# A change to a kernel

A Trainium2 kernel in Tile. Each change is traced through the code before it is run; then its result is given, and at the end why.

## The inputs

From the reference program:

~~~python
kernel_name = 'mk_gnn_resnorm_d1_gnn_r8_6c7342'
_drawn_inputs = setup_inputs
def setup_inputs(seed: int=0):
    np.random.seed(seed)
    _w = jnp.asarray
    def _rec_inputs():
        import jax
        import jax.numpy as jnp
        _gk = jax.random.key(seed)
        x = -0.0005121 + 1.001 * jax.random.normal(jax.random.fold_in(_gk, 1), (12500, 64), jnp.float32)
        _s = jax.random.randint(jax.random.fold_in(_gk, 2), (100000,), 0, 12500, jnp.int32)
        _d = jax.random.randint(jax.random.fold_in(_gk, 3), (100000,), 0, 12500, jnp.int32)
        _loop = jnp.arange(12500, dtype=jnp.int32)
        src = jnp.concatenate([_s, _d, _loop])
        dst = jnp.concatenate([_d, _s, _loop])
        _o = jnp.argsort(dst, stable=True)
        src = src[_o]
        dst = dst[_o]
        edge_attr_32 = 0.000216709 + 1.00012 * jax.random.normal(jax.random.fold_in(_gk, 12), (212500, 32), jnp.float32)
        return (x, src, dst, edge_attr_32)
    x, src, dst, edge_attr_32 = _rec_inputs()
    def _L0_gnn_setup():
        import jax, jax.numpy as jnp
        import numpy as np
        N_NODES = 6250
        N_EDGES = 100000
        D_NODE = 64
        D_EDGE = 32
        D_HID = 128
        def _mlp(x, W1, b1, W2, b2):
            return jax.nn.relu(x @ W1 + b1) @ W2 + b2
        key = jax.random.key(seed)
        ks = jax.random.split(key, 12)
        inp = {'nodes': jax.random.normal(ks[0], (N_NODES, D_NODE), dtype=jnp.float32), 'row': jax.random.randint(ks[1], (N_EDGES,), 0, N_NODES, dtype=jnp.int32), 'col': jax.random.randint(ks[2], (N_EDGES,), 0, N_NODES, dtype=jnp.int32), 'edge_features': jax.random.normal(ks[3], (N_EDGES, D_EDGE), dtype=jnp.float32)}
        d_in_msg = 2 * D_NODE + D_EDGE
        inp['mW1'] = jax.random.normal(ks[4], (d_in_msg, D_HID), dtype=jnp.float32) / np.sqrt(d_in_msg)
        inp['mb1'] = jnp.zeros((D_HID,), dtype=jnp.float32)
        inp['mW2'] = jax.random.normal(ks[5], (D_HID, D_NODE), dtype=jnp.float32) / np.sqrt(D_HID)
        inp['mb2'] = jnp.zeros((D_NODE,), dtype=jnp.float32)
        d_in_upd = 2 * D_NODE
        inp['uW1'] = jax.random.normal(ks[6], (d_in_upd, D_HID), dtype=jnp.float32) / np.sqrt(d_in_upd)
        inp['ub1'] = jnp.zeros((D_HID,), dtype=jnp.float32)
        inp['uW2'] = jax.random.normal(ks[7], (D_HID, D_NODE), dtype=jnp.float32) / np.sqrt(D_HID)
        inp['ub2'] = jnp.zeros((D_NODE,), dtype=jnp.float32)
        return inp
    _L0_gnn_all = _L0_gnn_setup()
    _L0_gnn_in = {k: v for k, v in _L0_gnn_all.items() if k in ('mW1', 'mb1', 'mW2', 'mb2', 'uW1', 'ub1', 'uW2', 'ub2')}
    del _L0_gnn_all
    return {'x': x, 'src': src, 'dst': dst, 'edge_attr_32': edge_attr_32, 'L0_gnn_mW1': _L0_gnn_in['mW1'], 'L0_gnn_mb1': _L0_gnn_in['mb1'], 'L0_gnn_mW2': _L0_gnn_in['mW2'], 'L0_gnn_mb2': _L0_gnn_in['mb2'], 'L0_gnn_uW1': _L0_gnn_in['uW1'], 'L0_gnn_ub1': _L0_gnn_in['ub1'], 'L0_gnn_uW2': _L0_gnn_in['uW2'], 'L0_gnn_ub2': _L0_gnn_in['ub2']}
def setup_inputs(seed=0):
    import zlib
    import numpy as np
    out = dict(_drawn_inputs(seed))
    spreads = {'L0_gnn_mb1': (0.0, 0.1),
     'L0_gnn_mb2': (0.0, 0.1),
     'L0_gnn_ub1': (0.0, 0.437),
     'L0_gnn_ub2': (0.0, 0.358)}
    factors = {}
    for name, (base, spread) in spreads.items():
        noise = np.random.default_rng([zlib.crc32(name.encode()), seed]).standard_normal(out[name].shape)
        drawn = base * np.exp(spread * noise) if base else spread * noise
        out[name] = jnp.asarray(drawn.astype(out[name].dtype))
    for name, factor in factors.items():
        out[name] = (out[name] * factor).astype(out[name].dtype)
    return out
~~~

## The kernel

This version passes the check below.

~~~python
from contextlib import ExitStack
import numpy as np
import concourse.bass as bass
import concourse.tile as tile
from concourse import mybir
from concourse.masks import make_identity
from concourse._compat import with_exitstack
F32 = mybir.dt.float32
BF16 = mybir.dt.bfloat16
I32 = mybir.dt.int32
U8 = mybir.dt.uint8
AF = mybir.ActivationFunctionType
ALU = mybir.AluOpType
ET = mybir.EngineType
PSUM = bass.MemoryType.PSUM
DRAM = bass.MemoryType.DRAM
P = 128
N = 12500
E = 212500
D = 64
DE = 32
H = 128
EPS = 1e-5
W = 32
TG = 3
GE = TG * P
G = (E + GE - 1) // GE
SB = 4
AHEAD = 16
RING = AHEAD + 4
BLOCKS = 3
NW = 2 * SB
COUNT = 96
NH = 3
NT = (E + P - 1) // P
NP = N + 44
CH = 512
NEAR_NODES = 1024
BITS = 16
LIMITS = (0, 12, 18)
SHORT = 10
LEAD = 6
TIMES = 4
BEGIN = 18
CHECKED = 8
VCOLS = (12, 8)
ACOLS = (12, 12)
COLS = sum(VCOLS + ACOLS)
SPAN = 8
def tiles_of(g):
    n = min(GE, E - g * GE)
    return [min(P, n - j * P) for j in range((n + P - 1) // P)]
def plan():
    import math
    def least(g):
        q = min(1.0, g * GE / E)
        return g * GE * N / E - 6.0 * math.sqrt((E - N) * q * (1 - q)) * N / E - 6
    chunks, b = [], 0
    for e in [c * CH for c in range(1, N // CH + 1)] + [N]:
        n = e - b
        chunks.append((b, *((P, n // P) if n % P == 0 else (n // 2, 2)),
                       next((g for g in range(G) if least(g) >= e), G)))
        b = e
    return chunks
PLAN = plan()
TABLE = [(b, min(4, (NP - b) // P)) for b in range(0, NP, CH)]
FIRST_FREE = 6 + len(TABLE) - 1
COPIED = []
while BEGIN - (-P * (len(COPIED) + 1) // COLS) < G - SHORT:
    COPIED.append(BEGIN - (-P * (len(COPIED) + 1) // COLS))
class Own:
    def __init__(self, nc, ctx):
        def on(name, *shape, of=nc.sbuf_tensor):
            return ctx.enter_context(of(name, list(shape), F32)).ap()
        self.s = [on(f"own_s{i}", P, TG, D + W) for i in range(RING)]
        self.st = [on(f"own_st{i}", P, SB * GE) for i in range(BLOCKS)]
        self.wm = [on(f"own_wm{i}", P, H) for i in range(NW)]
        self.h = [on(f"own_h{i}", P, TG, H) for i in range(NH)]
        self.ident = on("own_ident", P, P)
        self.one = on("own_one", P, 1)
        self.at = (nc.sbuf_base + 31) // 32 * 32
        self.xc = on("own_xc", P, NP)
        self.agg = on("own_agg", P, NP)
        self.ps = [[on(f"own_ps{i}{k}", P, 512, of=nc.psum_tensor) for k in range(3)]
                   for i in range(2)]
@with_exitstack
def ordered(ctx: ExitStack, tc: tile.TileContext, a, own, ok):
    nc = tc.nc
    x, out = a["x"], a["out"]
    const = ctx.enter_context(tc.tile_pool(name="const", bufs=1))
    dram = ctx.enter_context(tc.tile_pool(name="dram", bufs=1, space=DRAM))
    rowp = ctx.enter_context(tc.tile_pool(name="rows", bufs=2))
    iop = ctx.enter_context(tc.tile_pool(name="iota_ps", bufs=1, space=PSUM))
    ups = ctx.enter_context(tc.tile_pool(name="upd_ps", bufs=1, space=PSUM))
    ixp = ctx.enter_context(tc.tile_pool(name="index", bufs=2))
    early = ctx.enter_context(ExitStack())
    temp = early.enter_context(tc.tile_pool(name="temp", bufs=1))
    ident, wm = own.ident, own.wm
    xc, agg = own.xc, own.agg
    xc_bytes = xc.bitcast(U8)
    src_sb = const.tile([P, NT], I32, name="src_sb")
    first = 16 * TG
    nc.sync.dma_start(src_sb[:, :first], a["src"][:, :first])
    loads, places_by, copy_by, relu_by, sums_by, wm_by, turn_by = ({} for _ in range(7))
    efs_by, hidden_by = {}, {}
    columned = set(COPIED)
    def after(first, *others):
        tc.declare_no_dep(first.ins, group="quiet", reason="waits for the last of a step")
        for i in others:
            tc.add_manual_dep(
                first.ins, i.ins.name,
                mybir.DependencyInfo(mybir.DependencyClass.Sync, mybir.DependencyReason.DATA),
                reason="the kernel's own rings",
            )
        return first
    before = {}
    def ordered_by_steps(i):
        engine = i.ins.engine
        tc.declare_no_dep(i.ins, group="features", keep=before.get(engine, []),
                          reason="TensorE's step has read what the last turn of the ring wrote")
        tc.add_to_no_dep_group("features", i.ins)
        before[engine] = [i.ins]
        return i
    def gather(g):
        s = own.s[g % RING]
        loads[g] = [
            nc.gpsimd.indirect_dma_start(
                out=s[:p, j, :D], out_offset=None, in_=x[:, :],
                in_offset=bass.IndirectOffsetOnAxis(
                    ap=src_sb[:p, g * TG + j : g * TG + j + 1], axis=0),
            )
            for j, p in enumerate(tiles_of(g)) if j or g not in columned
        ]
        for i in loads[g]:
            after(i, *([turn_by[g - RING]] if g >= RING else []))
    iota_i = const.tile([P, W], F32, name="iota_i")
    nc.gpsimd.iota(iota_i, pattern=[[1, W]], base=0, channel_multiplier=0,
                   allow_small_or_imprecise_dtypes=True)
    ident_t = const.tile([P, P], F32, name="ident_t")
    make_identity(nc, ident_t)
    for g in range(AHEAD):
        gather(g)
    ones = const.tile([P, P], F32, name="ones")
    nc.vector.memset(ones, 1.0)
    eps = const.tile([P, 1], F32, name="eps")
    nc.vector.memset(eps, EPS)
    zero = const.tile([P, NP // P], F32, name="zero")
    nc.vector.memset(zero, 0.0)
    nc.vector.tensor_copy(ident, ident_t)
    nc.vector.memset(own.one, 1.0)
    iota = iop.tile([P, W], F32, name="iota")
    nc.vector.tensor_copy(iota, iota_i)
    nc.vector.memset(xc[:, N:], 0.0)
    first_i = temp.tile([P, G], I32, name="first_i")
    nc.sync.dma_start(first_i, a["firsts"].to_broadcast([P, G]))
    dlc_i = temp.tile([P, G * TG], I32, name="dlc_i")
    nc.sync.dma_start(dlc_i, a["dst_cols"])
    def rest(n0, n1):
        nc.scalar.activation(xc[D : D + W, n0:n1],
                             ident[D : D + W, D : D + 1].to_broadcast([W, n1 - n0]), AF.Copy)
    nc.sync.dma_start(xc[COUNT : COUNT + 1, :].rearrange("o (p n) -> o p n", p=P), zero)
    w1b = const.tile([D + 1, H], F32, name="w1b")
    nc.scalar.dma_start(w1b[:D, :], a["mW1"][D : 2 * D, :])
    nc.scalar.dma_start(w1b[D :, :], a["mb1"][None, :])
    nc.scalar.dma_start(xc[:D, :NEAR_NODES], a["xT"][:, :NEAR_NODES])
    rest(0, NEAR_NODES)
    wm_loads = [
        [nc.sync.dma_start(t[:D, :], a["mW1"][:D, :]),
         nc.sync.dma_start(t[D + W :, :], a["mW1"][2 * D :, :])] for t in wm
    ]
    def bit(k):
        nodes = [NEAR_NODES + (N - NEAR_NODES) * i // BITS for i in (k, k + 1)]
        tiles = [first + (NT - first) * i // BITS for i in (k, k + 1)]
        nc.sync.dma_start(src_sb[:, slice(*tiles)], a["src"][:, slice(*tiles)])
        nc.sync.dma_start(xc[:D, slice(*nodes)], a["xT"][:, slice(*nodes)])
    halves = [(0, G // 2), (G // 2, G)]
    firsts_f = [own.ps[0][k][:, : g1 - g0] for k, (g0, g1) in enumerate(halves)]
    for f, (g0, g1) in zip(firsts_f, halves):
        nc.vector.tensor_copy(f, first_i[:, g0:g1])
    high = temp.tile([1, G], F32, name="high")
    nc.vector.memset(high, float(N - 1))
    for g0, g1 in zip(LIMITS, [*LIMITS[1:], FIRST_FREE]):
        nc.vector.memset(high[:, g0:g1], float(CH * (1 + max(1, g0 - 6)) - W))
    start_f = temp.tile([1, G], F32, name="start_f")
    for f, (g0, g1) in zip(firsts_f, halves):
        nc.vector.tensor_scalar(start_f[:, g0:g1], f[0:1, :], 0.0, None, ALU.max)
    nc.vector.tensor_tensor(start_f, start_f, high, ALU.min)
    start_i = const.tile([1, G], I32, name="start_i")
    nc.vector.tensor_copy(start_i, start_f)
    dlc = const.tile([P, G * TG], F32, name="dlc")
    nc.vector.tensor_copy(dlc, dlc_i)
    for f, (g0, g1) in zip(firsts_f, halves):
        part = dlc[:, g0 * TG : g1 * TG].rearrange("p (g j) -> p g j", j=TG)
        nc.vector.tensor_tensor(
            part, part, f.unsqueeze(2).to_broadcast([P, g1 - g0, TG]), ALU.subtract)
    w2t = const.tile([D, H], F32, name="w2t")
    nc.scalar.dma_start(w2t, a["mW2T"])
    b2 = const.tile([D, 1], F32, name="b2")
    nc.scalar.dma_start(b2, a["mb2"][:, None])
    u1s = const.tile([D, H], F32, name="u1s")
    nc.scalar.dma_start(u1s, a["uW1"][D:, :])
    ux = const.tile([COUNT + 1, H], F32, name="ux")
    nc.vector.memset(ux, 0.0)
    nc.scalar.dma_start(ux[:D, :], a["uW1"][:D, :])
    nc.scalar.dma_start(ux[D : D + 1, :], a["ub1"][None, :])
    u2 = const.tile([H, D], F32, name="u2")
    nc.scalar.dma_start(u2, a["uW2"])
    same = const.tile([D + 1, D], F32, name="same")
    nc.vector.tensor_copy(same[:D], ident_t[:D, :D])
    nc.scalar.dma_start(same[D :, :], a["ub2"][None, :])
    nc.scalar.activation(agg.rearrange("p (a b) -> p a b", a=P),
                         zero.unsqueeze(1).to_broadcast([P, P, NP // P]), AF.Copy)
    rest(NEAR_NODES, NP)
    wc = const.tile([H, H], F32, name="wc")
    starts, rows_at, indices, columns_by = {}, {}, {}, {}
    by_dst = dram.tile([NP, H], F32, name="by_dst")
    written = []
    up = None
    def combined():
        wps = ups.tile([H, CH], F32, name="u_ps").rearrange("p (n h) -> p n h", n=4)
        nc.tensor.matmul(wps[:, 0], w2t, u1s, start=True, stop=True)
        nc.tensor.matmul(wps[0:1, 1], b2, u1s, start=True, stop=True)
        nc.vector.tensor_copy(wc, wps[:, 0])
        nc.vector.tensor_copy(ux[COUNT : COUNT + 1, :], wps[0:1, 1])
    def ordered_edges():
        off = temp.tile([P, G * TG], F32, name="off")
        valid = temp.tile([P, 2], F32, name="valid")
        nc.vector.tensor_scalar(off, dlc, 0.0, 0.0, ALU.is_ge, ALU.add, accum_out=valid[:, 0:1])
        nc.vector.tensor_scalar(off, dlc, W - 1.0, 0.0, ALU.is_le, ALU.add, accum_out=valid[:, 1:2])
        low = temp.tile([1, G], F32, name="low")
        opens = [0, *(closes for *_, closes in PLAN)]
        for (base, *_), g0, g1 in zip([*PLAN, (N,)], opens, [*opens[1:], G]):
            if g0 < g1:
                nc.vector.memset(low[:, g0:g1], float(base))
        wrong = temp.tile([1, 2, G], F32, name="wrong")
        nwrong = temp.tile([1, 1], F32, name="nwrong")
        first_f = temp.tile([1, G], F32, name="first_f")
        nc.vector.tensor_copy(first_f, first_i[0:1, :])
        nc.vector.tensor_tensor(wrong[:, 0], first_f, low, ALU.is_lt)
        nc.vector.tensor_tensor(wrong[:, 1], first_f, high, ALU.is_gt)
        nc.vector.tensor_reduce(nwrong, wrong, mybir.AxisListType.XY, ALU.add)
        vps = ups.tile([H, CH], F32, name="u_ps")
        for i in range(2):
            nc.tensor.matmul(vps[0:1, 0:1], ones[:, 0:1], valid[:, i : i + 1], start=i == 0,
                             stop=i == 1)
        nv = temp.tile([1, 1], F32, name="nv")
        nc.vector.tensor_tensor(nv, vps[0:1, 0:1], nwrong, ALU.subtract)
        nc.vector.tensor_scalar(ok, nv, float(E + P * G * TG), None, ALU.is_equal)
    def inputs(b):
        if b * SB >= G:
            return
        c0, c1 = b * SB * GE, min(E, (b + 1) * SB * GE)
        efs_by[b] = nc.sync.dma_start(own.st[b % BLOCKS][D + W :, : c1 - c0], a["efT"][:, c0:c1])
        after(efs_by[b], *([hidden_by[(b - BLOCKS + 1) * SB - 1]] if b >= BLOCKS else []))
    def columns(g):
        t, c = own.st[g // SB % BLOCKS], (g % SB) * GE
        return t, c, sum(tiles_of(g))
    def places(b):
        g, n = b * SB, min(SB, G - b * SB)
        if n <= 0:
            return
        _, v = nc.values_load_multi_w_load_instructions(
            start_i[0:1, g : g + n], engines=[ET.DVE], min_val=0, max_val=N - 1,
            skip_runtime_bounds_check_because="they were clamped to the nodes on the chip",
        )
        for i in range(n):
            starts[g + i] = v[i]
    def projected(c):
        base, n = TABLE[c]
        ps = ups.tile([H, CH], F32, name="u_ps").rearrange("p (n h) -> p n h", n=4)
        for j in range(n):
            nc.tensor.matmul(ps[:, j], xc[: D + 1, base + j * P :][:, :P], w1b,
                             start=True, stop=True)
        t = rowp.tile([P, 4, H], F32, name="t")
        nc.scalar.activation(t[:, :n], ps[:, :n], AF.Copy)
        written.append(after(nc.sync.dma_start(
            by_dst[base : base + n * P, :].rearrange("(n p) h -> p n h", n=n), t[:, :n])))
    def window(g):
        if g >= G:
            return
        if g % SB == 0:
            n = min(SB, G - g)
            _, v = nc.values_load_multi_w_load_instructions(
                start_i[0:1, g : g + n], engines=[ET.SP], min_val=0, max_val=N - 1,
                skip_runtime_bounds_check_because="they were clamped to the nodes on the chip",
            )
            rows_at.update(zip(range(g, g + n), v))
        wm_by[g] = nc.sync.dma_start(wm[g % NW][D : D + W, :],
                                     by_dst[bass.ds(rows_at.pop(g), W), :])
        after(wm_by[g], *written, *([hidden_by[g - NW]] if g >= NW else []))
        written.clear()
    def onehot(g):
        if g >= G:
            return
        places_by[g] = nc.vector.tensor_tensor(
            own.s[g % RING][:, :, D:], iota.unsqueeze(1).to_broadcast([P, TG, W]),
            dlc[:, g * TG : (g + 1) * TG].unsqueeze(2).to_broadcast([P, TG, W]), ALU.is_equal,
        )
        after(places_by[g], *([sums_by[g - RING]] if g >= RING else []))
    def turn(g, ps):
        s = own.s[g % RING]
        xt = ps[0][: D + W, :GE]
        did = [
            nc.tensor.transpose(xt[:, j * P : j * P + p], s[:p, j, :], ident[:p, :p])
            for j, p in enumerate(tiles_of(g))
        ]
        def copy(step):
            t, c, n = columns(g)
            turn_by[g] = step
            whole = [(slice(D + W), slice(n))]
            apart = [(slice(D, D + W), slice(P)), (slice(D + W), slice(P, n))]
            copies = [
                ordered_by_steps(
                    after(nc.scalar.activation(t[r, c : c + n][:, m], xt[r, m], AF.Copy), step))
                for r, m in (apart if g in columned else whole)
            ]
            if g >= BLOCKS * SB:
                after(copies[0], hidden_by[g - BLOCKS * SB])
            copy_by[g] = copies
            return copies
        return did, [*loads.pop(g), places_by[g]], copy
    def hidden(g, ps):
        t, c, n = columns(g)
        sizes = tiles_of(g)
        pre = ps[1][:, : TG * H].rearrange("p (j h) -> p j h", h=H)
        did = [
            nc.tensor.matmul(pre[:p, j, :], t[:, c + j * P : c + j * P + p], wm[g % NW],
                             start=True, stop=True)
            for j, p in enumerate(sizes)
        ]
        needs = [*copy_by[g], *columns_by.get(g, {}).values(), wm_by[g], efs_by[g // SB],
                 *(wm_loads[g] if g < NW else ())]
        def relu(step):
            hidden_by[g] = step
            h = own.h[g % NH]
            if len(set(sizes)) == 1:
                relu_by[g] = [nc.vector.tensor_scalar(h, pre, 0.0, None, ALU.max)]
            else:
                relu_by[g] = [nc.vector.tensor_scalar(h[:p, j, :], pre[:p, j, :], 0.0, None, ALU.max)
                              for j, p in enumerate(sizes)]
            for i in relu_by[g]:
                after(i, step, *([sums_by[g - NH]] if g >= NH else []))
            return relu_by[g]
        return did, needs, relu
    def sums(g, ps):
        h, s = own.h[g % NH], own.s[g % RING]
        sizes = tiles_of(g)
        sg = ps[2][:, : TIMES * W].rearrange("p (t w) -> p t w", w=W)
        counted = ps[2][0:1, TIMES * W :][:, :W]
        did = []
        for j, p in enumerate(sizes):
            did.append(nc.tensor.matmul(
                sg, h[:p, j, :],
                s[:p, j, D:].unsqueeze(1).to_broadcast([p, TIMES, W]),
                start=j == 0, stop=j == len(sizes) - 1))
        for j, p in enumerate(sizes):
            did.append(nc.tensor.matmul(counted, own.one[:p], s[:p, j, D:],
                                        start=j == 0, stop=j == len(sizes) - 1))
        def add(step):
            sums_by[g] = step
            at = bass.ds(starts.pop(g), W)
            count = xc[COUNT : COUNT + 1, at]
            if between:
                between.pop()()
            a = after(nc.vector.tensor_tensor(agg[:, at], sg[:, 0, :], agg[:, at], ALU.add), step)
            return [a, after(nc.vector.tensor_tensor(count, counted, count, ALU.add), step)]
        return did, [*relu_by[g], *copy_by[g]], add
    def update(base, p, n):
        rows, q = slice(base, base + p * n), p * n
        def inner():
            u_ps = ups.tile([H, CH], F32, name="u_ps")
            nc.tensor.matmul(u_ps[:, :q], wc, agg[:, rows], start=True, stop=False)
            nc.tensor.matmul(u_ps[:, :q], ux, xc[: COUNT + 1, rows], start=False, stop=True)
            return u_ps
        def relu(u_ps):
            u = up.tile([H, CH], F32, name="u")
            nc.scalar.activation(u[:, :q], u_ps[:, :q], AF.Relu)
            return u
        def outer(u):
            y = ups.tile([H, CH], F32, name="u_ps")[:, : 4 * D].rearrange("p (n d) -> p n d", n=4)
            for k in range(n):
                at = k * p
                nc.tensor.matmul(y[:p, k], xc[: D + 1, base + at : base + at + p], same,
                                 start=True, stop=False)
                nc.tensor.matmul(y[:p, k], u[:, at : at + p], u2, start=False, stop=True)
            return y
        def stats(y):
            parts = up.tile([P, 4, nc.vector.BN_STATS_DIM], F32, name="stats")
            mv = up.tile([P, 4, nc.vector.BN_AGGR_DIM], F32, name="mv")
            for k in range(n):
                nc.vector.bn_stats(parts[:p, k], y[:p, k])
                nc.vector.bn_aggr(mv[:p, k], parts[:p, k])
            return y, mv
        def root(ym):
            y, mv = ym
            rstd = up.tile([P, 4], F32, name="rstd")
            nc.scalar.activation(rstd[:p, :n], mv[:p, :n, 1], AF.Sqrt, bias=eps[:p])
            return y, mv, rstd
        def scaled(ymr):
            y, mv, rstd = ymr
            nc.vector.reciprocal(rstd[:p, :n], rstd[:p, :n])
            o = up.tile([P, 4, D], F32, name="o")
            for k in range(n):
                nc.vector.tensor_scalar(
                    o[:p, k], y[:p, k], mv[:p, k, 0:1], rstd[:p, k : k + 1],
                    ALU.subtract, ALU.mult,
                )
            queue = nc.scalar if base + q == N else nc.sync
            queue.dma_start(out[rows, :].rearrange("(n p) d -> p n d", p=p), o[:p, :n])
        return [inner, relu, outer, stats, root, scaled]
    def indexes(i):
        n = min(SPAN * COLS, P * len(COPIED) - i * SPAN * COLS)
        if n > 0:
            indices[i] = ixp.tile([1, SPAN * COLS], I32, name="index")
            nc.sync.dma_start(indices[i][:, :n], a["src_copied"][:, i * SPAN * COLS :][:, :n])
    def addresses(i):
        if i in indices:
            t = indices[i][:, : min(SPAN * COLS, P * len(COPIED) - i * SPAN * COLS)]
            nc.vector.tensor_scalar(t, t, 4.0, float(own.at), ALU.mult, ALU.add)
    def registers(k, *parts):
        i, n = divmod(k - BEGIN, SPAN)
        if i < 0:
            return
        all_parts = [*((ET.DVE, c) for c in VCOLS), *((ET.Activation, c) for c in ACOLS)]
        for part in parts:
            engine, count = all_parts[part]
            c0 = (k - BEGIN) * COLS + sum(c for _, c in all_parts[:part])
            count = min(count, P * len(COPIED) - c0)
            if count <= 0:
                return
            b = c0 - i * SPAN * COLS
            _, v = nc.values_load_multi_w_load_instructions(
                indices[i][0:1, b : b + count], engines=[engine],
                min_val=own.at, max_val=own.at + 4 * (N - 1),
                skip_runtime_bounds_check_because="a source is one of the nodes",
            )
            held[part] = engine, c0, v
    def fetch(*parts):
        for part in parts:
            engine, c0, v = held.pop(part, (None, 0, ()))
            for q, at in enumerate(v, c0):
                g, c = COPIED[q // P], q % P
                t, first_c, _ = columns(g)
                o = t.bitcast(U8)[:D, 4 * (first_c + c) : 4 * (first_c + c + 1)]
                x_at = xc_bytes[:D, bass.ds(at - own.at, 4)]
                by = columns_by.setdefault(g, {})
                new = engine not in by
                if engine == ET.DVE:
                    by[engine] = nc.vector.tensor_copy(o, x_at)
                else:
                    by[engine] = nc.scalar.activation(o, x_at, AF.Copy)
                ordered_by_steps(after(by[engine],
                                       *([hidden_by[g - BLOCKS * SB]] if new else [])))
    waiting = [(closes, update(base, p, n)) for base, p, n, closes in PLAN]
    now = []
    def step_update(g):
        nonlocal now
        if not now and waiting and waiting[0][0] <= g:
            steps = waiting.pop(0)[1]
            now = [steps[0](), *steps[1:]]
        elif now:
            got = now[1](now[0])
            now = [got, *now[2:]] if len(now) > 2 else []
    users = {part: [[], []] for part in (turn, hidden, sums)}
    def step(*work):
        parts, used = [], []
        for part, g in work:
            ps, old = own.ps[g % 2], users[part][g % 2]
            parts.append((part, g, *part(g, ps)))
            used += old
        did = [i for p in parts for i in p[2]]
        after(did[0], *used, *(i for p in parts for i in p[3]))
        for i in did[:-1]:
            tc.no_tile_sem_insts.add(i.ins.name)
            tc.add_to_no_dep_group("quiet", i.ins)
        for g in [g for part, g, *_ in parts if part is sums]:
            step_update(g)
        for part, g, _, _, follow in parts:
            users[part][g % 2] = follow(did[-1])
    inputs(0)
    inputs(1)
    for g in range(LEAD):
        onehot(g)
    places(0)
    projected(0)
    projected(1)
    for g in range(SB):
        window(g)
    indexes(0)
    made = summed = 0
    between, held = [], {}
    for k in range(G):
        if k < BITS:
            bit(k)
        if 1 < k < len(TABLE):
            projected(k)
        if k == CHECKED:
            addresses(0)
            combined()
            ordered_edges()
            early.close()
            up = ctx.enter_context(tc.tile_pool(name="upd", bufs=2))
        if k % SB == 2:
            inputs(k // SB + 2)
        if k % SB == 1:
            places(k // SB + 1)
        if k < G - SHORT:
            between.append(lambda: registers(k, 0))
            step((turn, k), *([(hidden, k - 2)] if k > 1 else []),
                 *([(sums, k - 4)] if k > 3 else []))
            made, summed = max(0, k - 1), max(0, k - 3)
            if between:
                between.pop()()
            fetch(0)
        else:
            step((turn, k))
            for _ in range(2):
                if summed < made:
                    step((sums, summed))
                    summed += 1
            for _ in range(2):
                if made <= k:
                    step((hidden, made))
                    made += 1
        window(k + SB)
        onehot(k + LEAD)
        if k < G - SHORT:
            for part in range(1, len(VCOLS + ACOLS)):
                registers(k, part)
                fetch(part)
            if k >= BEGIN and (k - BEGIN) % SPAN == 0:
                indexes((k - BEGIN) // SPAN + 1)
            if k >= BEGIN and (k - BEGIN) % SPAN == SPAN - 2:
                addresses((k - BEGIN) // SPAN + 1)
        if k + AHEAD < G:
            gather(k + AHEAD)
    while summed < G:
        step((sums, summed))
        summed += 1
    while now or waiting:
        step_update(G)
R = 4
FULL = E // (P * R)
TAIL = E - FULL * R * P
LOAD = 4
NEAR = 3
ROWS = (N + P + P - 1) // P * P
SUMS = H + 1
CHUNKS = [(c * P * R, P, R) for c in range(N // (P * R))]
REST = N - len(CHUNKS) * P * R
CHUNKS.append((N - REST, REST // 2, 2))
assert REST % 2 == 0 and REST // 2 <= P and 0 < TAIL < P
@with_exitstack
def unordered(ctx: ExitStack, tc: tile.TileContext, a, own):
    nc = tc.nc
    x, out, src, dst = a["x"], a["out"], a["src"], a["dst_cols"]
    mW1, mb1, uW1 = a["mW1"], a["mb1"], a["uW1"]
    const = ctx.enter_context(tc.tile_pool(name="zconst", bufs=1))
    dram = ctx.enter_context(tc.tile_pool(name="zdram", bufs=1, space=DRAM))
    NF = FULL * R
    src_sb, dst_sb = (own.agg[:, i * (NF + 1) : (i + 1) * (NF + 1)].bitcast(I32) for i in (0, 1))
    nc.sync.dma_start(src_sb, src)
    nc.scalar.dma_start(dst_sb, dst[:, : NF + 1])
    w1ab = const.tile([D + 1, 2, H], F32, name="w1ab")
    nc.sync.dma_start(w1ab[:D], mW1[0 : 2 * D, :].rearrange("(s k) h -> k s h", s=2))
    nc.vector.memset(w1ab[D : D + 1, 0, :], 0.0)
    nc.sync.dma_start(w1ab[D : D + 1, 1, :], mb1[None, :])
    w1c = const.tile([DE, H], F32, name="w1c")
    nc.sync.dma_start(w1c, mW1[2 * D :, :])
    w2 = const.tile([H, D], F32, name="w2")
    nc.sync.dma_start(w2, a["mW2"])
    b2 = const.tile([1, D], F32, name="zb2")
    nc.sync.dma_start(b2, a["mb2"][None, :])
    u1 = const.tile([D, 2, H], F32, name="u1")
    nc.sync.dma_start(u1, uW1.rearrange("(s k) h -> k s h", s=2))
    u1b = const.tile([H, 1], F32, name="u1b")
    nc.sync.dma_start(u1b, a["ub1"][:, None])
    u2 = const.tile([H, D], F32, name="zu2")
    nc.sync.dma_start(u2, a["uW2"])
    u2b = const.tile([1, D], F32, name="zu2b")
    nc.sync.dma_start(u2b, a["ub2"][None, :])
    xT_sb = own.xc[: D + 1, :N]
    nc.vector.memset(xT_sb[D : D + 1, :], 1.0)
    nc.scalar.dma_start(xT_sb[:D, :], a["xT"])
    ident = const.tile([P, P], F32, name="zident")
    make_identity(nc, ident)
    ones = const.tile([P, P], F32, name="zones")
    nc.vector.memset(ones, 1.0)
    eps = const.tile([P, 1], F32, name="zeps")
    nc.vector.memset(eps, EPS)
    before = const.tile([P, P], F32, name="before")
    nc.gpsimd.affine_select(
        before, ones, pattern=[[-1, P]], base=0, channel_multiplier=1,
        compare_op=ALU.is_gt, fill=0.0,
    )
    spare = const.tile([P, 1], F32, name="spare")
    nc.gpsimd.iota(spare, pattern=[[0, 1]], base=N, channel_multiplier=1,
                   allow_small_or_imprecise_dtypes=True)
    dst_f, away = (own.agg[:, i * (NF + 1) : (i + 1) * (NF + 1)] for i in (2, 3))
    nc.vector.tensor_copy(dst_f, dst_sb)
    nc.vector.tensor_scalar(away, dst_f, -1.0, spare, ALU.mult, ALU.add)
    tables = [dram.tile([ROWS, SUMS], F32, name=f"sums{r}") for r in range(R)]
    per = ROWS // P
    part = per // 3
    assert part * 3 == per
    with tc.tile_pool(name="zero", bufs=1) as zp:
        zero = zp.tile([P, part * SUMS], F32, name="zzero")
        nc.vector.memset(zero, 0.0)
        for t in tables:
            flat = t.rearrange("(p a) w -> p (a w)", p=P)
            for k in range(3):
                nc.sync.dma_start(flat[:, k * part * SUMS : (k + 1) * part * SUMS], zero)
    by_src = dram.tile([N, H], F32, name="by_src")
    by_dst = dram.tile([N, H], F32, name="zby_dst")
    with tc.tile_pool(name="nodes", bufs=3) as np_, tc.tile_pool(
        name="znodes_ps", bufs=1, space=PSUM
    ) as nps:
        for base, p, n in CHUNKS:
            s = np_.tile([P, R, H], F32, name="za")
            d = np_.tile([P, R, H], F32, name="zb")
            ps = nps.tile([P, R, 2, H], F32, name="zps")
            for k in range(n):
                nc.tensor.matmul(
                    ps[:p, k].rearrange("p s h -> p (s h)"), xT_sb[:, base + k : base + p * n : n],
                    w1ab.rearrange("k s h -> k (s h)"), start=True, stop=True,
                )
            nc.vector.tensor_copy(s[:p, :n], ps[:p, :n, 0, :])
            nc.scalar.activation(d[:p, :n], ps[:p, :n, 1, :], AF.Copy)
            rows = slice(base, base + p * n)
            nc.sync.dma_start(by_src[rows, :].rearrange("(p n) h -> p n h", p=p), s[:p, :n])
            nc.scalar.dma_start(by_dst[rows, :].rearrange("(p n) h -> p n h", p=p), d[:p, :n])
    with tc.tile_pool(name="zef", bufs=3) as efp, tc.tile_pool(
        name="zedge", bufs=3
    ) as ep, tc.tile_pool(name="zedge_ps", bufs=2, space=PSUM) as eps_:
        ef_tiles = {}
        gathered = {}
        span = LOAD * R * P
        def load(b):
            c0, c1 = b * span, min(E, (b + 1) * span)
            if c0 < c1:
                t = efp.tile([DE, span], F32, name="ef_t")
                nc.sync.dma_start(t[:, : c1 - c0], a["efT"][:, c0:c1])
                ef_tiles[b] = t
        def tiles(g):
            return (R, P) if g < FULL else (1, TAIL)
        def gather(g):
            m, p = tiles(g)
            at = 4 * (NF + 1) + g % (NEAR + 2) * 2 * R * H
            s, d = (own.agg[:, at + i * R * H :][:, : R * H].rearrange("p (r h) -> p r h", h=H)
                    for i in (0, 1))
            for j in range(m):
                t = g * R + j
                for o, table, idx in ((s, by_src, src_sb), (d, by_dst, dst_sb)):
                    nc.gpsimd.indirect_dma_start(
                        out=o[:p, j, :], out_offset=None, in_=table[:, :],
                        in_offset=bass.IndirectOffsetOnAxis(ap=idx[:p, t : t + 1], axis=0),
                    )
            gathered[g] = s, d
        def edges(g):
            m, p = tiles(g)
            t0 = g * R
            row = eps_.tile([P, R, P], F32, name="row", tag="zps")
            same = ep.tile([P, R, P], F32, name="same")
            sums = ep.tile([P, R, SUMS], F32, name="sums")
            earlier = ep.tile([P, R], F32, name="earlier")
            unused = ep.tile([P, P], F32, name="unused")
            rows_to = ep.tile([P, R], I32, name="rows_to")
            go = ep.tile([P, R], F32, name="go")
            for j in range(m):
                nc.tensor.transpose(
                    row[:p, j, :p], dst_f[:p, t0 + j : t0 + j + 1].to_broadcast([p, p]),
                    ident[:p, :p],
                )
            for j in range(m):
                col = dst_f[:p, t0 + j : t0 + j + 1]
                nc.vector.scalar_tensor_tensor(
                    same[:p, j, :p], row[:p, j, :p], col, ones[:p, :p],
                    op0=ALU.is_equal, op1=ALU.mult, accum_out=sums[:p, j, H:SUMS],
                )
                nc.vector.scalar_tensor_tensor(
                    unused[:p, :p], row[:p, j, :p], col, before[:p, :p],
                    op0=ALU.is_equal, op1=ALU.mult, accum_out=earlier[:p, j : j + 1],
                )
            nc.vector.scalar_tensor_tensor(
                go[:p, :m], earlier[:p, :m], 0.0, away[:p, t0 : t0 + m],
                op0=ALU.is_gt, op1=ALU.mult,
            )
            nc.vector.tensor_tensor(rows_to[:p, :m], go[:p, :m], dst_f[:p, t0 : t0 + m], ALU.add)
            hp = eps_.tile([P, R, H], F32, name="hp", tag="zps")
            t = ef_tiles[g // LOAD]
            for j in range(m):
                c = (g % LOAD) * R * P + j * P
                nc.tensor.matmul(hp[:p, j, :], t[:, c : c + p], w1c, start=True, stop=True)
            s, d = gathered.pop(g)
            pre = ep.tile([P, R, H], F32, name="zpre")
            nc.vector.tensor_tensor(pre[:p, :m], hp[:p, :m], s[:p, :m], ALU.add)
            nc.vector.tensor_tensor(pre[:p, :m], pre[:p, :m], d[:p, :m], ALU.add)
            h = ep.tile([P, R, H], F32, name="zh")
            nc.scalar.activation(h[:p, :m], pre[:p, :m], AF.Relu)
            sp = eps_.tile([P, R, H], F32, name="sp", tag="zps")
            for j in range(m):
                nc.tensor.matmul(sp[:p, j, :], same[:p, j, :p], h[:p, j, :], start=True, stop=True)
            nc.scalar.activation(sums[:p, :m, :H], sp[:p, :m], AF.Copy)
            for j in range(m):
                nc.gpsimd.indirect_dma_start(
                    out=tables[j][:, :],
                    out_offset=bass.IndirectOffsetOnAxis(ap=rows_to[:p, j : j + 1], axis=0),
                    in_=sums[:p, j, :], in_offset=None, compute_op=ALU.add,
                )
        load(0)
        load(1)
        for g in range(NEAR):
            gather(g)
        for g in range(FULL + 1):
            if g % LOAD == 0:
                load(g // LOAD + 2)
            if g + NEAR <= FULL:
                gather(g + NEAR)
            edges(g)
    with tc.tile_pool(name="zupd", bufs=2) as up, tc.tile_pool(
        name="zupd_in", bufs=2
    ) as ip, tc.tile_pool(name="zupd_ps", bufs=2, space=PSUM) as ups:
        for base, p, n in CHUNKS:
            rows = slice(base, base + p * n)
            q = p * n
            tab = ip.tile([P, R, R, SUMS], F32, name="tab")
            for r in range(R):
                eng = nc.sync if r % 2 else nc.scalar
                eng.dma_start(
                    tab[:p, r, :n], tables[r][rows, :].rearrange("(p n) w -> p n w", p=p)
                )
            xin = ip.tile([P, R, D], F32, name="zxin")
            nc.sync.dma_start(xin[:p, :n], x[rows, :].rearrange("(p n) d -> p n d", p=p))
            nc.vector.tensor_tensor(tab[:p, 0, :n], tab[:p, 0, :n], tab[:p, 1, :n], ALU.add)
            nc.vector.tensor_tensor(tab[:p, 2, :n], tab[:p, 2, :n], tab[:p, 3, :n], ALU.add)
            nc.vector.tensor_tensor(tab[:p, 0, :n], tab[:p, 0, :n], tab[:p, 2, :n], ALU.add)
            hT_ps = ups.tile([H, P * R], F32, name="hT_ps", tag="zps")
            cT_ps = ups.tile([1, P * R], F32, name="cT_ps", tag="zps")
            for k in range(n):
                nc.tensor.transpose(hT_ps[:, k * p : (k + 1) * p], tab[:p, 0, k, :H], ident[:p, :p])
                nc.tensor.transpose(cT_ps[:, k * p : (k + 1) * p], tab[:p, 0, k, H:SUMS],
                                    ident[:p, :p])
            hT = up.tile([H, P * R], F32, name="hT")
            nc.scalar.activation(hT[:, :q], hT_ps[:, :q], AF.Copy)
            cT = up.tile([1, P * R], F32, name="cT")
            nc.vector.tensor_copy(cT[:, :q], cT_ps[:, :q])
            ag_ps = ups.tile([D, P * R], F32, name="ag_ps", tag="zps")
            nc.tensor.matmul(ag_ps[:, :q], w2, hT[:, :q], start=True, stop=False)
            nc.tensor.matmul(ag_ps[:, :q], b2, cT[:, :q], start=False, stop=True)
            ag = up.tile([D, P * R], F32, name="ag")
            nc.vector.tensor_copy(ag[:, :q], ag_ps[:, :q])
            xk = up.tile([D, P * R], F32, name="xk")
            for k in range(n):
                nc.vector.tensor_copy(xk[:, k * p : (k + 1) * p],
                                      xT_sb[:D, base + k : base + q : n])
            u_ps = ups.tile([H, P * R], F32, name="zu_ps", tag="zps")
            nc.tensor.matmul(u_ps[:, :q], u1[:, 0, :], xk[:, :q], start=True, stop=False)
            nc.tensor.matmul(u_ps[:, :q], u1[:, 1, :], ag[:, :q], start=False, stop=True)
            u = up.tile([H, P * R], F32, name="zu")
            nc.scalar.activation(u[:, :q], u_ps[:, :q], AF.Relu, bias=u1b)
            o_ps = ups.tile([P, R, D], F32, name="o_ps", tag="zps")
            for k in range(n):
                nc.tensor.matmul(o_ps[:p, k], u[:, k * p : (k + 1) * p], u2,
                                 start=True, stop=False)
                nc.tensor.matmul(o_ps[:p, k], ones[:1, :p], u2b, start=False, stop=True)
            y = up.tile([P, R, D], F32, name="zy")
            nc.vector.tensor_tensor(y[:p, :n], o_ps[:p, :n], xin[:p, :n], ALU.add)
            stats = up.tile([P, R, nc.vector.BN_STATS_DIM], F32, name="zstats")
            mv = up.tile([P, R, nc.vector.BN_AGGR_DIM], F32, name="zmv")
            for k in range(n):
                nc.vector.bn_stats(stats[:p, k], y[:p, k])
                nc.vector.bn_aggr(mv[:p, k], stats[:p, k])
            rstd = up.tile([P, R], F32, name="zrstd")
            nc.scalar.activation(rstd[:p, :n], mv[:p, :n, 1], AF.Sqrt, bias=eps[:p])
            nc.vector.reciprocal(rstd[:p, :n], rstd[:p, :n])
            o = up.tile([P, R, D], F32, name="zo")
            for k in range(n):
                nc.vector.tensor_scalar(
                    o[:p, k], y[:p, k], mv[:p, k, 0:1], rstd[:p, k : k + 1],
                    ALU.subtract, ALU.mult,
                )
            nc.sync.dma_start(out[rows, :].rearrange("(p n) d -> p n d", p=p), o[:p, :n])
@with_exitstack
def gnn_layer(ctx: ExitStack, nc, a):
    own = Own(nc, ctx)
    tc = ctx.enter_context(tile.TileContext(nc))
    flag = ctx.enter_context(tc.tile_pool(name="flag", bufs=1))
    ok = flag.tile([1, 1], I32, name="ok")
    with tc.manual_schedule():
        ordered(tc, a, own, ok)
    good = nc.values_load(ok[0:1, 0:1], min_val=0, max_val=1,
                          skip_runtime_bounds_check_because="a comparison's result")
    with tc.If(good == 0):
        with tc.manual_schedule():
            unordered(tc, a, own)
def kernel(**inputs):
    import concourse.bacc as bacc
    from concourse.bass_utils import run_bass_kernel_spmd
    v = {k.removeprefix("L0_gnn_"): np.asarray(a) for k, a in inputs.items()}
    x, ef = v["x"], v["edge_attr_32"]
    def padded(d, n, fill):
        return np.concatenate([d, np.full(n - len(d), fill, d.dtype)])
    arrays = {
        "x": x,
        "xT": x.T,
        "src": padded(v["src"], NT * P, 0).reshape(NT, P).T,
        "src_copied": np.concatenate([v["src"][g * GE :][:P] for g in COPIED])[None],
        "dst_cols": padded(v["dst"], G * TG * P, -1).reshape(G * TG, P).T,
        "firsts": v["dst"][::GE].reshape(1, G),
        "efT": ef.T,
        "mW2T": v["mW2"].T,
    }
    for k in ("mW1", "mb1", "mW2", "mb2", "uW1", "ub1", "uW2", "ub2"):
        arrays[k] = v[k]
    nc = bacc.Bacc("TRN2", target_bir_lowering=False, num_devices=1)
    given, args = {}, {}
    for k, a in arrays.items():
        given[f"in_{k}"] = a = np.ascontiguousarray(a)
        args[k] = nc.dram_tensor(f"in_{k}", a.shape, mybir.dt.from_np(a.dtype),
                                 kind="ExternalInput").ap()
    args["out"] = nc.dram_tensor("out", (N, D), F32, kind="ExternalOutput").ap()
    gnn_layer(nc, args)
    r = run_bass_kernel_spmd(nc, [given], core_ids=[0])
    return r.results[0]["out"]
~~~

## The check

Each version is built for the chip and then run in the instruction-level simulator with its race detector on. The run must end, and the outputs must be finite and agree with the reference within bounds. A version can fail by a data race, a semaphore race, a deadlock, NaN or inf, wrong values, a read of memory that it has not written, or a refusal by the build. The simulator fills memory that was never written with NaN and refuses most reads of bytes that still belong to an earlier tile. Tile gives a tile its slot at its first write; tiles of one tag take their slots in the order in which the code first writes them, while other ready work may be reordered; a deadlock over slots is found when the kernel is built.

## Change 1, to the kernel above

~~~diff
--- before.py
+++ after.py
@@ -43,8 +43,8 @@
 TIMES = 4
 BEGIN = 18
 CHECKED = 8
-VCOLS = (12, 8)
-ACOLS = (12, 12)
+VCOLS = (12, 12)
+ACOLS = (12, 8, 8)
 COLS = sum(VCOLS + ACOLS)
 SPAN = 8
 def tiles_of(g):
@@ -80,6 +80,7 @@
         self.one = on("own_one", P, 1)
         self.at = (nc.sbuf_base + 31) // 32 * 32
         self.xc = on("own_xc", P, NP)
+        self.agg_at = (nc.sbuf_base + 31) // 32 * 32
         self.agg = on("own_agg", P, NP)
         self.ps = [[on(f"own_ps{i}{k}", P, 512, of=nc.psum_tensor) for k in range(3)]
                    for i in range(2)]
@@ -187,6 +188,14 @@
     nc.vector.tensor_tensor(start_f, start_f, high, ALU.min)
     start_i = const.tile([1, G], I32, name="start_i")
     nc.vector.tensor_copy(start_i, start_f)
+    sums_at = const.tile([1, G // SB + 1, 2, SB], I32, name="sums_at")
+    for i, base in enumerate((own.agg_at, own.at)):
+        for g0, g1 in ((0, G // SB * SB), (G // SB * SB, G)):
+            b0, n = g0 // SB, min(SB, g1 - g0)
+            nc.vector.tensor_scalar(
+                sums_at[:, b0 : b0 + (g1 - g0) // n, i, :n],
+                start_f[:, g0:g1].rearrange("o (b n) -> o b n", n=n), 4.0, float(base),
+                ALU.mult, ALU.add)
     dlc = const.tile([P, G * TG], F32, name="dlc")
     nc.vector.tensor_copy(dlc, dlc_i)
     for f, (g0, g1) in zip(firsts_f, halves):
@@ -260,11 +269,15 @@
         if n <= 0:
             return
         _, v = nc.values_load_multi_w_load_instructions(
-            start_i[0:1, g : g + n], engines=[ET.DVE], min_val=0, max_val=N - 1,
+            sums_at[0:1, b], engines=[ET.DVE], min_val=own.at, max_val=own.agg_at + 4 * (N - 1),
             skip_runtime_bounds_check_because="they were clamped to the nodes on the chip",
         )
+        reason = "they are the starts, which were clamped to the nodes on the chip"
         for i in range(n):
-            starts[g + i] = v[i]
+            starts[g + i] = [
+                nc.s_assert_within(v[j * SB + i], base, base + 4 * (N - 1),
+                                   skip_runtime_bounds_check_because=reason)
+                for j, base in enumerate((own.agg_at, own.at))]
     def projected(c):
         base, n = TABLE[c]
         ps = ups.tile([H, CH], F32, name="u_ps").rearrange("p (n h) -> p n h", n=4)
@@ -358,11 +371,12 @@
                                         start=j == 0, stop=j == len(sizes) - 1))
         def add(step):
             sums_by[g] = step
-            at = bass.ds(starts.pop(g), W)
-            count = xc[COUNT : COUNT + 1, at]
+            to, count_to = starts.pop(g)
+            to = agg.bitcast(U8)[:, bass.ds(to - own.agg_at, 4 * W)].bitcast(F32)
+            count = xc_bytes[COUNT : COUNT + 1, bass.ds(count_to - own.at, 4 * W)].bitcast(F32)
             if between:
                 between.pop()()
-            a = after(nc.vector.tensor_tensor(agg[:, at], sg[:, 0, :], agg[:, at], ALU.add), step)
+            a = after(nc.vector.tensor_tensor(to, sg[:, 0, :], to, ALU.add), step)
             return [a, after(nc.vector.tensor_tensor(count, counted, count, ALU.add), step)]
         return did, [*relu_by[g], *copy_by[g]], add
     def update(base, p, n):
~~~

### Trace

1. The hunks.
- `VCOLS = (12, 12)`, `ACOLS = (12, 8, 8)`: `COLS` goes from 44 to 52, with five parts in place of four. Touches `COPIED`, the `index` tile, `registers`, `fetch`.
- `own.agg_at`: the SBUF base, rounded up to 32, taken just before `own_agg`.
- `sums_at`: new int32 tile `[1, G // SB + 1, 2, SB]` in `const`, written by four VectorE `tensor_scalar` from `start_f`.
- `places` loads `sums_at[0:1, b]` into VectorE registers in place of `start_i[0:1, g : g + n]`, and keeps two values per group.
- `add` addresses `agg` and the count row of `xc` through byte views at `to - own.agg_at` and `count_to - own.at`.

2. The numbers. `GE` = 384; 553 × 384 = 212352, so `G` = 554 and group 553 has 148 edges. `G // SB` = 138 and `G // SB * SB` = 552. `sums_at` has shape `[1, 139, 2, 4]`: blocks 0 to 138, eight words each.

3. Who writes `sums_at`? The loop runs `(g0, g1)` over `(0, 552)` and `(552, 554)` for i = 0 (`agg_at`) and i = 1 (`at`).
- First range: b0 = 0, n = min(4, 552) = 4. The output `sums_at[:, 0:138, i, :4]` matches `start_f[:, 0:552]` viewed as `[1, 138, 4]`. Blocks 0 to 137 are fully written.
- Second range: b0 = 138, n = min(4, 2) = 2, (554 − 552) // 2 = 1. The output `sums_at[:, 138:139, i, :2]` matches `[1, 1, 2]`.

In block 138, words `[0, 0:2]` and `[1, 0:2]` are written. Words `[0, 2:4]` and `[1, 2:4]` are not. The tile has no memset, and the diff holds no other writer. `start_f` is complete by then: the `min` with `high` stands two lines above, and all four reads come long before `early.close()` at k = 8.

4. Are the values exact? `agg_at` = `at` + 4 × 12544 = `at` + 50176, a multiple of 32, by the same rounding formula as `own.at`. The largest value is `agg_at` + 4 × 12499, inside a 224 KiB partition and far below 2^24, the limit up to which the Trainium skill, "VectorE: DVE Perf Modes", calls its fp32 arithmetic on integers exact. Float32 in, int32 out, immediates for scalars, both operands on partition 0 in SBUF: the operands are legal.

5. Who reads `sums_at`, and how much? `places(0)` runs before the loop, then `places(k // SB + 1)` at `k % SB == 1`.
- b = 0: eight words, all written. `v[j * SB + i]` gives `v[i]` for `agg` and `v[4 + i]` for the count row, which agrees with the `[2, SB]` layout and with the order `(own.agg_at, own.at)`.
- k = 281: b = 71, groups 284 to 287, eight written words.
- k = 549: b = 138, g = 552, n = 2.
- k = 553: b = 139, g = 556, n = −2, and `if n <= 0: return` stops it before the tile's end.

6. Does the load at b = 138 stay inside what step 3 wrote? The old operand was cut to `n`: `start_i[0:1, g : g + n]` read words 552 and 553 only. The new operand `sums_at[0:1, b]` carries no `:n`, so it names all eight words of block 138. `for i in range(n)` keeps only `v[0]`, `v[1]`, `v[4]`, `v[5]`, but that loop selects among results; the access pattern given to the load covers `[0, 2:4]` and `[1, 2:4]` too. Those 16 bytes have no writer under the name `sums_at`. `skip_runtime_bounds_check_because` removes the range check on the values, not the read. The call at k = 549 is unconditional, so this read of unwritten memory is in the program on every schedule.

7. What do those bytes hold? `const` is the first pool opened in `ordered`, with `bufs=1` and a tag per name, so no earlier tile is seen to own the slot. The bytes are never-written memory holding the simulator's NaN fill. The four extra values feed no address and no arithmetic, so NaN cannot reach an output this way. The fault is the read itself. Whether the loader drops loads whose results go unused is not in the printed lines; the verdict rests on the operand as written.

8. Does `add` reach the same bytes as before? `to - own.agg_at` = 4 × start with length 4 × 32 = 128 bytes, which is columns start to start + 31. With start ≤ 12499 the last byte is 49996 + 127 = 50123, below the row's 50176. The count view is row 96 of `xc` with the same offsets. The 4-byte alignment holds since every offset is a multiple of 4. The neighbours on VectorE are unchanged: add into `agg`, with the popped `registers(k, 0)` ahead of it, then the count add, both under `after(..., step)`. The views still name `agg` and `xc`, and the asserted ranges bound the offsets to 0 to 49996, the span the old `bass.ds` had. Values and ordering edges carry over.

9. `COPIED` with 52 columns. The entry is 18 + ceil(128 (m + 1) / 52) while below 544: 21, 23, 26, and so on. ceil(...) ≤ 525 needs m + 1 ≤ 27300 / 128 = 213.3, so 213 groups, the last at 543, 27264 columns in all. Column q is fetched at k = 18 + q // 52. For m = 0 the last column, 127, comes at k = 20, before group 21. For m = 212 column 27263 comes at k = 542, before `hidden(543)`.

10. Is a ring slot overwritten early? The first column of group m is fetched at k = 18 + floor(128 m / 52), at most 4 steps before g (m = 2: k = 22, g = 26). It waits on `hidden_by[g - 12]`, set at step g − 10, so that entry exists when `fetch` looks it up. The destination block of `own.st` is g // 4 % 3, last read by group g − 12 at those columns, and `after(..., hidden_by[g - BLOCKS * SB])` orders it for each engine's first copy.

11. The index tiles. A span is 416 words; 27264 = 65 × 416 + 224, so indices 0 to 65. `indexes(65)` is issued at k = 530, `addresses(65)` at k = 536, first read at k = 538. At k = 542, c0 = 27248 leaves 16 columns: part 0 takes 12, part 1 takes 4, and parts 2 to 4 return on `count <= 0`. b + count ends at 224, the loaded length. `range(1, len(VCOLS + ACOLS))` now runs parts 1 to 4, and `all_parts` has five entries.

12. Registers and space. VectorE now holds two values per group: at k = 4b + 1, groups 4b − 3 to 4b + 7 can be live, up to 22 values, plus 12 for a column part. The Trainium skill does not say how many registers an engine has, so this stays a possible refusal at build and is not shown. Added SBUF is 139 × 32 = 4448 bytes for `sums_at` and 2 × 256 for `index`; the total is not formed here.

13. Weighing. A refusal for registers or space would come first in time, but it is only possible. The load of step 6 is present on every schedule and reads 16 bytes that step 3 shows nobody writes. The rest closes. The forecast is a failure at `places(138)` by a read of unwritten memory; a pass is left open only if that read of unused words goes unremarked.

Verdict before the run: it reads memory that it has not written, or goes out of bounds (chance of passing: 24 in 100).

### Result

The version read memory that it had not written, or went out of bounds.

~~~text
RuntimeError: Attempt to read data for sbuf tensor sums_at_284 (id: 57) accessed memory that's partially uninitialized
~~~

## Trying a fix

Step 6 found this fault: the message's `sums_at_284` is the tile `sums_at`, and its "partially uninitialized" fits `places(138)` loading eight words of block 138, four of them unwritten. A repair can write those words; filling them with valid addresses keeps the contiguous load and `j * SB + i`.

~~~diff
--- before.py
+++ after.py
@@ -197,4 +197,7 @@
                 start_f[:, g0:g1].rearrange("o (b n) -> o b n", n=n), 4.0, float(base),
                 ALU.mult, ALU.add)
+        nc.vector.tensor_scalar(
+            sums_at[:, G // SB, i, G % SB :], zero[0:1, : SB - G % SB], 4.0, float(base),
+            ALU.mult, ALU.add)
     dlc = const.tile([P, G * TG], F32, name="dlc")
     nc.vector.tensor_copy(dlc, dlc_i)
~~~

Two small VectorE writes fill words `[0, 2:4]` and `[1, 2:4]` of block 138 with `own.agg_at` and `own.at`, so every word that any `places` call loads is written and in range. `zero` is already set and has 98 columns, so no space is added. The build reached the simulator, which makes a register or space refusal unlikely. What remains is a later fault in the last steps or a race over the byte views. Chance of passing: 88 in 100.

The patched version passed the check.

The run confirms that block 138 is now readable in full; the patched version was not run on a chip. The two writes give the four words valid addresses, but `places(138)` still loads eight words and keeps four, so every address used is as before. The patch therefore quiets the check on unused words. It gives up no part of the change and costs two small VectorE writes.

## Why change 1 failed

The rule comes from the message: a register load like this one fails when part of its operand is unwritten, whether or not the values are used. Before the change the load was cut to `start_i[0:1, g : g + n]`, so the last, partial block named only words that `tensor_copy` had written.

By the code only the checker objects: `for i in range(n)` discards the other values. On a chip: not run.

The trace in hindsight. Step 6 decided it, setting the uncut operand `sums_at[0:1, b]` against the words that step 3 found written. One slip in step 3: the `min` with `high` "stands two lines above"; it stands three lines above the declaration of `sums_at`, with no effect on the finding. Step 7 left the handling of unused results open; the message shows that the unwritten words were read. Step 12's doubt over registers and space is settled: the build was accepted, and the patched version carries the same loads and tiles.

To carry over. When a per-group table is reshaped into fixed blocks and the group count is no multiple of the block size, compare the slice written in the last block with the slice that the load names, not with the values that are used afterwards.
